# A change to a kernel

A Trainium2 kernel in raw Bass. Each change is traced through the code before it is run; then its result is given, and at the end why.

## The kernel

This version passes the check below. Parts that the changes do not touch are left out, as marked.

~~~python
from contextlib import ExitStack
import concourse.bass as bass
from concourse import mybir
ALU = mybir.AluOpType
ACT = mybir.ActivationFunctionType
F32 = mybir.dt.float32
BF16 = mybir.dt.bfloat16
U16 = mybir.dt.uint16
AX_X = mybir.AxisListType.X
P = 128
TB = 512
DMA = 16
EPS = 1e-5
Q_PART = (0, 0, 1, 0, 2, 1)
K_PART = (0, 1, 0, 2, 0, 1)
ALIBI = 4
def project(nc, dram, T, C, H):
    NT = T // TB
    KC = C // P
    MQK = 2 * C // P
    SUB = TB // P
    D = C // H
    G = H // 4
    SCALE = float(D) ** -0.5
    assert NT % 2 == 0 and 2 * D == 32
    with ExitStack() as ctx:
        def sb(name, shape, dt):
            return ctx.enter_context(nc.sbuf_tensor(name, shape, dt))
        def sem(name):
            return ctx.enter_context(nc.semaphore(name))
        xT = sb("xT", [P, 2, KC, TB], F32)
        w_qkv = sb("w_qkv", [P, KC, 3 * C], F32)
        b_qk = sb("b_qk", [P, MQK], F32)
        b_qk_scaled = sb("b_qk_scaled", [P, MQK], F32)
        b_v = sb("b_v", [P, C], F32)
        full = sb("full", [P, 2, TB], F32)
        rest = sb("rest", [P, 2, TB], F32)
        parts = sb("parts", [P, 4, 3, TB], BF16)
        v_ones = sb("v_ones", [P, 2, SUB, G, 4, 2, D], F32)
        qk_psum = ctx.enter_context(nc.psum_tensor("qk_psum", [P, MQK, TB], F32))
        v_psum = ctx.enter_context(nc.psum_tensor("v_psum", [P, SUB // 2, 2, C], F32))
        w_loaded = sem("w_loaded")
        x_loaded = [sem("x_loaded_0"), sem("x_loaded_1")]
        bias_ready = sem("bias_ready")
        ones_ready = sem("ones_ready")
        qk_ready = sem("qk_ready")
        v_ready = sem("v_ready")
        full_ready = sem("full_ready")
        step_done = sem("step_done")
        parts_ready = sem("parts_ready")
        parts_stored = [sem(f"parts_stored_{i}") for i in range(4)]
        v_sb_ready = sem("v_sb_ready")
        v_stored = [sem("v_stored_0"), sem("v_stored_1")]
        waits_passed = sem("waits_passed")
        block = ctx.enter_context(nc.Block())
        @block.sync
        def _(sp):
# ... lines 58 to 68 stand in the diff
            pe.wait_ge(w_loaded, 3 * DMA)
            with pe.Fori(0, NT // 2) as i:
                for u in range(2):
                    pe.wait_ge(x_loaded[u], DMA * i + DMA)
                    for m in range(MQK):
                        pe.wait_ge(full_ready, 2 * MQK * i + MQK * u + m + 1)
                        for k in range(KC):
                            mm = nc.tensor.matmul(qk_psum[:, m, :], w_qkv[:, k, m * P:(m + 1) * P],
                                                  xT[:, u, k, :], start=k == 0, stop=k == KC - 1)
                        mm.then_inc(qk_ready, 1)
                    pe.wait_ge(v_sb_ready, 2 * i + u + 1)
                    for s in range(SUB):
                        for k in range(KC):
                            mm = nc.tensor.matmul(v_psum[:, s // 2, s % 2, :], xT[:, u, k, s * P:(s + 1) * P],
                                                  w_qkv[:, k, 2 * C:3 * C], start=k == 0, stop=k == KC - 1)
                    mm.then_inc(v_ready, 1)
        @block.scalar
        def _(act):
            act.sem_inc(full_ready, MQK)
            act.wait_ge(bias_ready, 1)
            with act.Fori(0, NT // 2) as i:
                for u in range(2):
                    for m in range(MQK):
                        n = MQK * u + m
# ... lines 93 to 99 stand in the diff
                                             bias=b_qk_scaled[:, m:m + 1], scale=scale).then_inc(full_ready, 1)
        @block.vector
        def _(dve):
            dve.sem_inc(parts_ready, 2)
            dve.sem_inc(v_sb_ready, 1)
            nc.vector.memset(v_ones[:], 1.0).then_inc(ones_ready, 1)
            dve.wait_ge(w_loaded, 3 * DMA)
            h = MQK // 2
            nc.vector.tensor_scalar_mul(b_qk_scaled[:, 0:h], b_qk[:, 0:h], SCALE)
            nc.vector.tensor_copy(b_qk_scaled[:, h:MQK], b_qk[:, h:MQK]).then_inc(bias_ready, 1)
            dve.wait_ge(ones_ready, 1)
            with dve.Fori(0, NT // 2) as i:
                for u in range(2):
                    for m in range(MQK):
                        n = MQK * u + m
                        dve.wait_ge(full_ready, 2 * MQK * i + n + 1 + MQK)
                        nc.vector.tensor_sub(rest[:, m % 2], full[:, m % 2], parts[:, m, 0]).then_inc(step_done, 1)
                        dve.wait_ge(step_done, 4 * MQK * i + 2 * n + 1)
                        nc.vector.tensor_copy(parts[:, m, 1], rest[:, m % 2]).then_inc(step_done, 1)
# ... lines 119 to 125 stand in the diff
                            v_psum[:, s // 2, s % 2, :].rearrange("p (h d) -> p h d", d=D),
                            b_v[:].rearrange("p (h d) -> p h d", d=D))
# ... lines 128 to 173 stand in the diff
    SUB = TB // P
    D = C // H
# ... lines 176 to 195 stand in the diff
        def ps(name, shape, dt):
            return ctx.enter_context(nc.psum_tensor(name, shape, dt))
# ... lines 198 to 204 stand in the diff
        ident = sb("ident", [P, P], BF16)
        chunk_max = sb("chunk_max", [P, NT, 16, 4], F32)
        row_max = sb("row_max", [P, NT, 16], F32)
        neg_parts = sb("neg_parts", [P, NT, 2, 16], BF16)
        neg_rows = sb("neg_rows", [32, NT, P], BF16)
        acc = sb("acc", [P, 2, TB], F32)
        recip = sb("recip", [P, 2, TB], F32)
        recip_y = sb("recip_y", [P, 2, TB], F32)
        y_out = sb("y_out", [P, 2, TB], F32)
        max_psum = ps("max_psum", [P, 2, 2 * TB], F32)
        score_psum = ps("score_psum", [P, SLOTS, TB], F32)
# ... lines 216 to 226 stand in the diff
        max_loaded = sem("max_loaded")
        scores_ready = sem("scores_ready")
        exp_done = sem("exp_done")
        pv_done = sem("pv_done")
        acc_copied = sem("acc_copied")
        norm_step = sem("norm_step")
        norm_ready = sem("norm_ready")
        y_ready = sem("y_ready")
        y_stored = [sem("y_stored_0"), sem("y_stored_1")]
        waits_passed = sem("waits_passed")
        block = ctx.enter_context(nc.Block())
        def load_q(sp, g, c):
            sp.dma_start(Qs[0:ALIBI, c], dram["alibi_q"].rearrange("(g j) r (n t) -> g n r j t", j=4, t=TB)[g, c]
                         ).then_inc(q_loaded[c], DMA)
# ... lines 241 to 391 stand in the diff
                    nc.vector.tensor_scalar_mul(neg_parts[:, tb, 0], row_max[:, tb], -1.0).then_inc(small_done, 1)
                    dve.wait_ge(small_done, small + 2)
# ... lines 394 to 441 stand in the diff
    KC = C // P
    KF = F // P
    G = H // 4
    D = C // H
    with ExitStack() as ctx:
        def sb(name, shape, dt):
            return ctx.enter_context(nc.sbuf_tensor(name, shape, dt))
        def ps(name, shape, dt):
            return ctx.enter_context(nc.psum_tensor(name, shape, dt))
        def sem(name):
            return ctx.enter_context(nc.semaphore(name))
        w_proj = sb("w_proj", [P, G, C], F32)
        b_proj = sb("b_proj", [P, C], F32)
        w1 = sb("w1", [P, KC, F], F32)
        w2 = sb("w2", [P, KC, F], F32)
        w3 = sb("w3", [P, KF, F], F32)
        w4 = sb("w4", [P, KF, F], F32)
        w5 = sb("w5", [P, KF, C], F32)
        scales = sb("scales", [P, 4, KF], F32)
        s5 = sb("s5", [P, C], F32)
        ident = sb("ident_f", [P, P], F32)
        minus_half = sb("minus_half", [P, SUB], F32)
        yT = sb("yT", [P, G, TB], F32)
        x = sb("x", [P, SUB, C], F32)
        z = sb("z", [P, SUB, C], F32)
        x1 = sb("x1", [P, SUB, C], F32)
        out_sb = sb("out_sb", [P, SUB, C], F32)
        x1T = sb("x1T", [P, KC, TB], F32)
        gate = sb("gate", [P, 2, TB], F32)
        hid = sb("hid", [P, 2, KF, TB], F32)
        stats = sb("stats", [P, SUB, 6], F32)
        moments = sb("moments", [P, SUB, 2], F32)
        var_eps = sb("var_eps", [P, SUB], F32)
        rstd = sb("rstd", [P, SUB], F32)
        row_psum = ps("row_psum", [P, 2, TB], F32)
        hid_psum = ps("hid_psum", [P, 4, TB], F32)
        w_loaded = sem("w_loaded_f")
        zeroed = sem("zeroed")
        y_loaded = sem("y_loaded")
        x_loaded = sem("x_loaded_f")
        proj_ready = sem("proj_ready")
        z_ready = sem("z_ready")
        stat_step = sem("stat_step")
        var_ready = sem("var_ready")
        rstd_ready = sem("rstd_ready")
        x1_ready = sem("x1_ready")
        turned = sem("turned")
        x1T_ready = sem("x1T_ready")
        hid_ready = sem("hid_ready")
        gate_ready = sem("gate_ready")
        up_ready = sem("up_ready")
        gelu_ready = sem("gelu_ready")
        down_ready = sem("down_ready")
        z2_ready = sem("z2_ready")
        sum_step = sem("sum_step")
        out_ready = sem("out_ready")
        out_stored = sem("out_stored")
        waits_passed = sem("waits_passed")
        block = ctx.enter_context(nc.Block())
        HT = 4 * KF
        W_DMAS = 4 + 1 + 5 + 2 + 1
        @block.sync
        def _(sp):
            sp.wait_ge(zeroed, 1)
            for j in range(4):
                sp.dma_start(w_proj[32 * j:32 * j + D], dram["w_proj"].rearrange("(g j d) n -> j d g n", j=4, d=D)[j]
                             ).then_inc(w_loaded, DMA)
            sp.dma_start(b_proj[:], dram["b_proj"]).then_inc(w_loaded, DMA)
            sp.dma_start(ident[:], dram["ident_f"]).then_inc(w_loaded, DMA)
            for w, name in ((w1, "w1T"), (w2, "w2T"), (w3, "h1T"), (w4, "h2T"), (w5, "w3T")):
                sp.dma_start(w[:], dram[name].rearrange("(k p) n -> p k n", p=P)).then_inc(w_loaded, DMA)
            sp.dma_start(scales[:], dram["scales"]).then_inc(w_loaded, DMA)
            sp.dma_start(s5[:], dram["s5"]).then_inc(w_loaded, DMA)
            with sp.Fori(0, NT) as i:
                sp.wait_ge(proj_ready, SUB * i)
                sp.dma_start(yT[:], dram["yT"].rearrange("g p (n t) -> n p g t", t=TB)[i]).then_inc(y_loaded, DMA)
                sp.wait_ge(z_ready, SUB * i)
                sp.dma_start(x[:], dram["x"].rearrange("(n s p) c -> n p s c", s=SUB, p=P)[i]).then_inc(x_loaded, DMA)
        @block.gpsimd
        def _(pool):
# ... lines 522 to 524 left out
            dst = dram["out"].rearrange("(n s p) c -> n p s c", s=SUB, p=P)
            with pool.Fori(0, NT) as i:
# ... lines 527 to 530 left out
                pool.sem_inc(waits_passed, 1)
# ... lines 532 to 534 left out
        def _(pe):
            pe.wait_ge(w_loaded, W_DMAS * DMA)
            with pe.Fori(0, NT) as i:
                pe.wait_ge(y_loaded, DMA * i + DMA)
                for s in range(SUB):
# ... lines 540 to 543 left out
                    for g in range(G):
                        mm = nc.tensor.matmul(row_psum[:, s % 2, 0:C], yT[:, g, s * P:(s + 1) * P], w_proj[:, g, :],
                                              start=g == 0, stop=g == G - 1)
                    mm.then_inc(proj_ready, 1)
                pe.wait_ge(z_ready, SUB * i + SUB)
                for s in range(SUB):
                    pe.wait_ge(x1_ready, SUB * i + s + 1)
                    for k in range(KC):
                        mm = nc.tensor.transpose(row_psum[:, k, s * P:(s + 1) * P], x1[:, s, k * P:(k + 1) * P], ident[:])
                mm.then_inc(turned, 1)
                pe.wait_ge(x1T_ready, KC * i + KC)
                for m in range(KF):
                    for t, w in enumerate((w1, w2)):
# ... lines 557 to 561 left out
                        for k in range(KC):
                            mm = nc.tensor.matmul(hid_psum[:, n % 4, :], w[:, k, m * P:(m + 1) * P], x1T[:, k, :],
                                                  start=k == 0, stop=k == KC - 1)
                        mm.then_inc(hid_ready, 1)
                for lay, w in enumerate((w3, w4)):
                    src = hid[:, lay]
                    for m in range(KF):
# ... lines 569 to 573 left out
                        for k in range(KF):
# ... lines 575 to 578 left out
                            mm = nc.tensor.matmul(hid_psum[:, n % 4, :], w[:, k, m * P:(m + 1) * P], src[:, k, :],
                                                  start=k == 0, stop=k == KF - 1)
                        mm.then_inc(hid_ready, 1)
                for s in range(SUB):
                    if s >= 2:
                        pe.wait_ge(z2_ready, SUB * i + s - 1)
                    for k in range(KF):
                        if s == 0:
                            pe.wait_ge(gelu_ready, 2 * KF * i + KF + k + 1)
                        mm = nc.tensor.matmul(row_psum[:, s % 2, 0:C], hid[:, 0, k, s * P:(s + 1) * P], w5[:, k, :],
                                              start=k == 0, stop=k == KF - 1)
                    mm.then_inc(down_ready, 1)
        @block.scalar
        def _(act):
            act.wait_ge(w_loaded, W_DMAS * DMA)
            with act.Fori(0, NT) as i:
                act.wait_ge(turned, i + 1)
                for k in range(KC):
                    nc.scalar.activation(x1T[:, k], row_psum[:, k], ACT.Copy).then_inc(x1T_ready, 1)
# ... lines 598 to 612 left out
        def _(dve):
            dve.wait_ge(w_loaded, W_DMAS * DMA)
            with dve.Fori(0, NT) as i:
                def layer_norm(src, dst, ready, half):
                    base = 2 * SUB * 2 * i + 2 * SUB * half
                    for s in range(SUB):
                        nc.vector.bn_stats(stats[:, s], src[:, s]).then_inc(stat_step, 1)
                    dve.wait_ge(stat_step, base + SUB)
                    dve.sem_inc(waits_passed, 1)
# ... lines 622 to 626 left out
                    for s in range(SUB):
                        nc.vector.tensor_scalar(dst[:, s], src[:, s], moments[:, s, 0:1], rstd[:, s:s + 1],
                                                ALU.subtract, ALU.mult).then_inc(ready, 1)
                dve.wait_ge(x_loaded, DMA * i + DMA)
# ... lines 631 to 640 left out
                for m in range(KF):
                    dve.wait_ge(gate_ready, KF * i + m + 1)
                    dve.wait_ge(hid_ready, HT * i + 2 * m + 2)
                    nc.vector.scalar_tensor_tensor(out=hid[:, 0, m], in0=hid_psum[:, (2 * m + 1) % 4],
                                                   scalar=scales[:, 1, m:m + 1], in1=gate[:, m % 2],
                                                   op0=ALU.mult, op1=ALU.mult).then_inc(up_ready, 1)
# ... lines 647 to 656 left out
def build(nc, dram, T, C, H, F):
    project(nc, dram, T, C, H)
    attention(nc, dram, T, C, H)
    ffn(nc, dram, T, C, H, F)
def kernel(**inputs):
# ... lines 662 to 666 left out
    T, C = x.shape
    H = 16
# ... lines 669 to 679 left out
    alibi_k = np.stack([pos % 128, pos - pos % 128, np.ones(T), np.ones(T)])
    alibi_q = np.stack([slope + 0 * pos, slope + 0 * pos, -slope * (pos % 128), -slope * (pos - pos % 128)], axis=1)
    future = np.where(np.arange(128)[None, :] > np.arange(128)[:, None], -1e30, 0.0)
    arrays = {
        "x": x,
        "xT": np.ascontiguousarray(x.T),
# ... lines 686 to 698 left out
        "ident": bf16_bits(np.eye(128)),
        "future": bf16_bits(future),
        "alibi_k": bf16_bits(alibi_k),
# ... lines 702 to 704 left out
    dram = {}
    for name, a in arrays.items():
        ap = nc.dram_tensor(name + "_dram", a.shape, _mybir.dt.from_np(a.dtype), kind="ExternalInput").ap()
        dram[name] = ap.bitcast(_mybir.dt.bfloat16) if a.dtype == np.uint16 else ap
    dram["parts"] = nc.dram_tensor("parts_dram", (3, 2 * C, T), _mybir.dt.bfloat16, kind="Internal").ap()
    dram["v_ones"] = nc.dram_tensor("v_ones_dram", (H // 4, 128, T // 128, 128), _mybir.dt.float32, kind="Internal").ap()
    dram["yT"] = nc.dram_tensor("yT_dram", (H // 4, 128, T), _mybir.dt.float32, kind="Internal").ap()
    dram["out"] = nc.dram_tensor("out_dram", (T, C), _mybir.dt.float32, kind="ExternalOutput").ap()
    build(nc, dram, T, C, H, F)
    r = run_bass_kernel_spmd(nc, [{k + "_dram": v for k, v in arrays.items()}], core_ids=[0])
    return r.results[0]["out_dram"].reshape(1, T, C)
~~~

## The check

Each version is built for the chip and then run in the instruction-level simulator with its race detector on. The run must end, and the outputs must be finite and agree with the reference within bounds. A version can fail by a data race, a semaphore race, a deadlock, NaN or inf, wrong values, a read of memory that it has not written, or a refusal by the build. The simulator fills memory that was never written with NaN and refuses most reads of bytes that still belong to an earlier tile.

## Change 1, to the kernel above

~~~diff
--- before.py
+++ after.py
@@ -58,11 +58,26 @@
             sp.dma_start(w_qkv[:], dram["w_attn"].rearrange("(k p) n -> p k n", p=P)).then_inc(w_loaded, DMA)
             sp.dma_start(b_qk[:], dram["b_qk"]).then_inc(w_loaded, DMA)
             sp.dma_start(b_v[:], dram["b_v"]).then_inc(w_loaded, DMA)
-            x_src = dram["xT"].rearrange("(k p) (n t) -> n p k t", p=P, t=TB)
+            for stored in (*parts_stored, *v_stored):
+                sp.sem_inc(stored, 1)
+            part_dst = dram["parts"].rearrange("c (m p) (n t) -> n m p c t", p=P, t=TB)
+            v_dst = dram["v_ones"].rearrange("g p (n s) e -> n g p s e", s=SUB)
             with sp.Fori(0, NT // 2) as i:
                 for u in range(2):
-                    sp.wait_ge(v_ready, 2 * i + u + 1)
-                    sp.dma_start(xT[:, u], x_src[2 * i + u]).then_inc(x_loaded[u], DMA)
+                    for m in range(MQK):
+                        sp.wait_ge(parts_ready, 2 * MQK * i + MQK * u + m + 3)
+                        sp.sem_inc(waits_passed, 1)
+                        sp.dma_start(part_dst[2 * i + u, m], parts[:, m]).then_inc(parts_stored[m], DMA)
+                    sp.wait_ge(v_sb_ready, 2 * i + u + 2)
+                    sp.sem_inc(waits_passed, 1)
+                    for g in range(G):
+                        sp.dma_start(v_dst[2 * i + u, g],
+                                     v_ones[:, u, :, g].rearrange("p s j c d -> p s (j c d)")
+                                     ).then_inc(v_stored[u], DMA)
+            for m in range(MQK):
+                sp.wait_ge(parts_stored[m], DMA * NT + 1)
+            for u in range(2):
+                sp.wait_ge(v_stored[u], DMA * G * NT // 2 + 1)
         @block.tensor
         def _(pe):
             pe.sem_inc(v_ready, 2)
@@ -93,7 +108,7 @@
                         scale = SCALE if m < MQK // 2 else 1.0
                         act.wait_ge(qk_ready, 2 * MQK * i + n + 1)
                         act.wait_ge(parts_ready, 2 * MQK * i + n + 1)
-                        act.wait_ge(parts_stored[m], 2 * DMA * i + DMA * u)
+                        act.wait_ge(parts_stored[m], 2 * DMA * i + DMA * u + 1)
                         nc.scalar.activation(full[:, m % 2], qk_psum[:, m, :], ACT.Identity,
                                              bias=b_qk_scaled[:, m:m + 1], scale=scale)
                         nc.scalar.activation(parts[:, m, 0], qk_psum[:, m, :], ACT.Identity,
@@ -119,7 +134,7 @@
                         dve.wait_ge(step_done, 4 * MQK * i + 2 * n + 2)
                         nc.vector.tensor_sub(parts[:, m, 2], rest[:, m % 2], parts[:, m, 1]).then_inc(parts_ready, 1)
                     dve.wait_ge(v_ready, 2 * i + u + 3)
-                    dve.wait_ge(v_stored[u], DMA * G * i)
+                    dve.wait_ge(v_stored[u], DMA * G * i + 1)
                     for s in range(SUB):
                         add = nc.vector.tensor_add(
                             v_ones[:, u, s, :, :, 0, :].rearrange("p g j d -> p (g j) d"),
@@ -128,46 +143,47 @@
                     add.then_inc(v_sb_ready, 1)
         @block.gpsimd
         def _(pool):
-            part_dst = dram["parts"].rearrange("c (m p) (n t) -> n m p c t", p=P, t=TB)
-            v_dst = dram["v_ones"].rearrange("g p (n s) e -> n g p s e", s=SUB)
+            x_src = dram["xT"].rearrange("(k p) (n t) -> n p k t", p=P, t=TB)
             with pool.Fori(0, NT // 2) as i:
                 for u in range(2):
-                    for m in range(MQK):
-                        pool.wait_ge(parts_ready, 2 * MQK * i + MQK * u + m + 3)
-                        pool.sem_inc(waits_passed, 1)
-                        pool.dma_start(part_dst[2 * i + u, m], parts[:, m]).then_inc(parts_stored[m], DMA)
-                    pool.wait_ge(v_sb_ready, 2 * i + u + 2)
+                    pool.wait_ge(v_ready, 2 * i + u + 1)
                     pool.sem_inc(waits_passed, 1)
-                    for g in range(G):
-                        pool.dma_start(v_dst[2 * i + u, g],
-                                       v_ones[:, u, :, g].rearrange("p s j c d -> p s (j c d)")
-                                       ).then_inc(v_stored[u], DMA)
-            for m in range(MQK):
-                pool.wait_ge(parts_stored[m], DMA * NT)
-            for u in range(2):
-                pool.wait_ge(v_stored[u], DMA * G * NT // 2)
+                    pool.dma_start(xT[:, u], x_src[2 * i + u]).then_inc(x_loaded[u], DMA)
 def plan(NT, SUB):
     LEAD = 3
-    steps = [(tb, sb) for tb in range(NT) for sb in range(SUB * (tb + 1))]
-    first_step = [SUB * SUB * 0 + sum(SUB * (b + 1) for b in range(tb)) for tb in range(NT + 1)]
-    chunks = [-(-(tb + 1) // 2) for tb in range(NT)]
-    units = [(tb, u, j, c) for tb in range(NT) for c in range(chunks[tb]) for u in range(SUB) for j in range(4)]
-    last_unit = [sum(16 * chunks[b] for b in range(tb + 1)) for tb in range(NT)]
-    width = [min(8, SUB * tb + u + 1 - 8 * c) for tb, u, _, c in units]
-    total = [0]
-    for w in width:
-        total.append(total[-1] + w)
-    units_before = []
-    for n in range(len(steps) + 1):
-        tb = max([b for b in range(NT) if first_step[b] - LEAD <= n], default=0)
-        if tb == NT - 1:
-            units_before.append(len(units))
-            continue
-        a, b = first_step[tb] - LEAD, first_step[tb + 1] - LEAD
-        done, due = total[last_unit[tb]], total[last_unit[tb + 1]]
-        goal = done + (due - done) * (n - a) / (b - a)
-        units_before.append(next(k for k in range(len(total)) if total[k] >= goal - 1e-9))
-    return steps, first_step, chunks, units, last_unit, units_before
+    PE_COLUMN, DVE_COLUMN, DVE_FIXED = 1 / 2.4, 1 / 0.96, 60.0
+    steps = [(p, tb, s) for p in range(2) for tb in range(NT) for s in range(SUB * (tb + 1))]
+    first_step = [n for n, (_, _, s) in enumerate(steps) if s == 0] + [len(steps)]
+    chunks = [-(-SUB * (tb + 1) // 8) for tb in range(NT)]
+    ring, unit_left = [], []
+    late = []
+    for p in range(2):
+        for tb in range(NT):
+            for c in range(chunks[tb]):
+                for u in range(SUB):
+                    for j in range(4):
+                        if len(late) and late[0][0] == len(ring):
+                            ring.append(("turn", late.pop(0)[1]))
+                        last = (c, u, j) == (chunks[tb] - 1, SUB - 1, 3)
+                        ring.append(("unit", (p, tb, u, j, c, last)))
+            late.append((len(ring) + 2, NT * p + tb))
+    ring.append(("turn", late.pop(0)[1]))
+    ring_before, r, pe, dve = [], 0, 0.0, 0.0
+    for n in range(len(steps)):
+        start = r
+        due = max(ring.index(("turn", k)) + 1 for k in range(2 * NT) if first_step[k] <= n + LEAD)
+        while r < len(ring) and (r < due or dve <= pe + 1000):
+            kind, what = ring[r]
+            if kind == "unit":
+                w = min(8, SUB * what[1] + what[2] + 1 - 8 * what[4]) * P
+                pe = max(pe, dve - 2000) + w * PE_COLUMN
+                dve = max(dve, pe) + w * DVE_COLUMN + DVE_FIXED
+            r += 1
+        ring_before.append((start, r))
+        _, tb, s = steps[n]
+        pe += 8 * PE_COLUMN * (TB - P * max(0, s - SUB * tb))
+    assert r == len(ring)
+    return steps, first_step, chunks, ring, ring_before
 def attention(nc, dram, T, C, H):
     NT = T // TB
     NB = T // P
@@ -176,20 +192,12 @@
     G = H // 4
     QK_ROWS = ALIBI + len(Q_PART) * D
     ROWS = QK_ROWS + 2
-    steps, first_step, chunks, units, last_unit, units_before = plan(NT, SUB)
-    NSTEP, NTILE, NUNIT = len(steps), 4 * len(steps), len(units) + NT
+    steps, first_step, chunks, ring, ring_before = plan(NT, SUB)
+    NSTEP, NTILE, NRING, NTB = len(steps), 4 * len(steps), len(ring), 2 * NT
     SLOTS = 3
     PSLOTS = 12
-    assert NTILE % SLOTS == 0 and NTILE % PSLOTS == 0 and NUNIT % 2 == 0 and ROWS <= P
-    ring = []
-    for k, unit in enumerate(units):
-        for tb in range(NT):
-            if k == last_unit[tb] + 2:
-                ring.append(("turn", tb))
-        ring.append(("unit", k))
-    ring.append(("turn", NT - 1))
-    place = {what: r for r, what in enumerate(ring)}
-    ring_before = [place[("unit", k)] if k < len(units) else len(ring) for k in units_before]
+    LAG = 2
+    assert NTILE % SLOTS == 0 and NTILE % PSLOTS == 0 and NRING % 2 == 0 and ROWS <= P
     with ExitStack() as ctx:
         def sb(name, shape, dt):
             return ctx.enter_context(nc.sbuf_tensor(name, shape, dt))
@@ -198,7 +206,7 @@
         def sem(name):
             return ctx.enter_context(nc.semaphore(name))
         Qs = sb("Qs", [P, NT, 4, TB], BF16)
-        Ks = sb("Ks", [P, NT, 4, TB], BF16)
+        Ks = sb("Ks", [P, 2, NT, 4, TB], BF16)
         Vs = sb("Vs", [P, NB, 4, 2 * D], F32)
         probs = sb("probs", [P, PSLOTS, TB], F32)
         future = sb("future", [P, P], BF16)
@@ -216,11 +224,10 @@
         y_psum = ps("y_psum", [P, TB], F32)
         const_loaded = sem("const_loaded")
         q_loaded = [sem(f"q_loaded_{c}") for c in range(NT)]
-        k_loaded = [sem(f"k_loaded_{c}") for c in range(NT)]
+        k_loaded = [[sem(f"k_loaded_{p}_{c}") for c in range(NT)] for p in range(2)]
         v_loaded = [sem(f"v_loaded_{c}") for c in range(NT)]
         ring_ready = sem("ring_ready")
         ring_free = sem("ring_free")
-        chunks_done = sem("chunks_done")
         small_done = sem("small_done")
         neg_ready = sem("neg_ready")
         neg_rows_ready = sem("neg_rows_ready")
@@ -241,151 +248,174 @@
             for n, part in enumerate(Q_PART):
                 src = dram["parts"][part].rearrange("(a g j d) (n t) -> a g n d j t", a=2, j=4, d=D, t=TB)
                 sp.dma_start(Qs[ALIBI + n * D:ALIBI + (n + 1) * D, c], src[0, g, c]).then_inc(q_loaded[c], DMA)
-        def load_k(sp, g, c):
+        def load_k(sp, g, p, c):
             for n, part in enumerate(K_PART):
                 src = dram["parts"][part].rearrange("(a g j d) (n t) -> a g n d j t", a=2, j=4, d=D, t=TB)
-                sp.dma_start(Ks[ALIBI + n * D:ALIBI + (n + 1) * D, c], src[1, g, c]).then_inc(k_loaded[c], DMA)
+                sp.dma_start(Ks[ALIBI + n * D:ALIBI + (n + 1) * D, p, c], src[1, g, c]).then_inc(k_loaded[p][c], DMA)
         def load_v(sp, g, c):
             sp.dma_start(Vs[:, SUB * c:SUB * (c + 1)].rearrange("p s j e -> p s (j e)"),
                          dram["v_ones"][g, :, SUB * c:SUB * (c + 1), :]).then_inc(v_loaded[c], DMA)
         Q_DMAS, K_DMAS = 1 + len(Q_PART), len(K_PART)
+        CONST_DMAS = 2 + 4 * 2 * 2
         @block.sync
         def _(sp):
             sp.dma_start(ident[:], dram["ident"]).then_inc(const_loaded, DMA)
             sp.dma_start(future[:], dram["future"]).then_inc(const_loaded, DMA)
-            for j in range(4):
-                sp.dma_start(Ks[0:ALIBI, :, j], dram["alibi_k"].rearrange("r (n t) -> r n t", t=TB)
-                             ).then_inc(const_loaded, DMA)
-                sp.dma_start(Ks[QK_ROWS:ROWS, :, j], dram["alibi_k"][2:4].rearrange("r (n t) -> r n t", t=TB)
-                             ).then_inc(const_loaded, DMA)
+            for p in range(2):
+                for j in range(4):
+                    sp.dma_start(Ks[0:ALIBI, p, :, j], dram["alibi_k"].rearrange("r (n t) -> r n t", t=TB)
+                                 ).then_inc(const_loaded, DMA)
+                    sp.dma_start(Ks[QK_ROWS:ROWS, p, :, j], dram["alibi_k"][2:4].rearrange("r (n t) -> r n t", t=TB)
+                                 ).then_inc(const_loaded, DMA)
             for c in range(NT):
                 load_q(sp, 0, c)
-                load_k(sp, 0, c)
+                load_k(sp, 0, 0, c)
                 load_v(sp, 0, c)
-            with sp.Fori(0, G - 1) as g:
+            for c in range(NT):
+                load_k(sp, 1, 1, c)
+            def next_q(i, p, g):
                 for c in range(NT):
-                    sp.wait_ge(scores_ready, NTILE * g + 4 * first_step[c + 1])
-                    load_q(sp, g + 1, c)
+                    sp.wait_ge(scores_ready, NTILE * i + 4 * first_step[NT * p + c + 1])
+                    load_q(sp, g, c)
+            def next_v(i, p, g):
                 for c in range(NT):
-                    n = first_step[NT - 1] + SUB * (c + 1)
-                    sp.wait_ge(scores_ready, NTILE * g + 4 * n)
-                    load_k(sp, g + 1, c)
-                    sp.wait_ge(pv_done, NSTEP * g + n + 3)
-                    load_v(sp, g + 1, c)
+                    n = first_step[NT * p + NT - 1] + SUB * (c + 1)
+                    sp.wait_ge(pv_done, NSTEP * i + n + PSLOTS // 4)
+                    load_v(sp, g, c)
+            with sp.Fori(0, G // 2 - 1) as i:
+                next_q(i, 0, 2 * i + 1)
+                next_v(i, 0, 2 * i + 1)
+                for c in range(NT):
+                    load_k(sp, 2 * i + 2, 0, c)
+                next_q(i, 1, 2 * i + 2)
+                next_v(i, 1, 2 * i + 2)
+                for c in range(NT):
+                    load_k(sp, 2 * i + 3, 1, c)
+            next_q(G // 2 - 1, 0, G - 1)
+            next_v(G // 2 - 1, 0, G - 1)
         @block.tensor
         def _(pe):
-            pe.sem_inc(pv_done, 3)
-            pe.wait_ge(const_loaded, 10 * DMA)
-            def max_unit(g, r):
-                kind, k = ring[r]
-                pe.wait_ge(ring_free, NUNIT * g + r + 1)
+            pe.sem_inc(pv_done, PSLOTS // 4)
+            pe.wait_ge(const_loaded, CONST_DMAS * DMA)
+            def ring_entry(i, r):
+                kind, what = ring[r]
+                pe.wait_ge(ring_free, NRING * i + r + 1)
                 if kind == "turn":
-                    pe.wait_ge(neg_ready, NT * g + k + 1)
+                    pe.wait_ge(neg_ready, NTB * i + what + 1)
                     nc.tensor.transpose(max_psum[0:32, r % 2, 0:P // 2].bitcast(BF16),
-                                        neg_parts[:, k].rearrange("p c n -> p (c n)"), ident[:]).then_inc(ring_ready, 1)
+                                        neg_parts[:, what % NT].rearrange("p c n -> p (c n)"), ident[:]
+                                        ).then_inc(ring_ready, 1)
                     return
-                tb, u, j, c = units[k]
-                if k == 0 or units[k - 1][0] != tb:
-                    pe.wait_ge(q_loaded[tb], Q_DMAS * DMA * g + Q_DMAS * DMA)
-                    pe.wait_ge(k_loaded[tb], K_DMAS * DMA * g + K_DMAS * DMA)
+                p, tb, u, j, c, _ = what
+                if (u, j, c) == (0, 0, 0):
+                    pe.wait_ge(q_loaded[tb], Q_DMAS * DMA * (2 * i + p + 1))
+                    pe.wait_ge(k_loaded[p][tb], K_DMAS * DMA * (i + 1))
                 q_block = Qs[0:QK_ROWS, tb, j, u * P:(u + 1) * P]
                 end = (SUB * tb + u + 1) * P
                 for s in range(8 * P * c, min(8 * P * (c + 1), end), TB):
                     w = min(TB, end - s)
                     diag = s + w == end
                     out = max_psum[:, r % 2, s - 8 * P * c:s - 8 * P * c + w]
-                    mm = nc.tensor.matmul(out, q_block, Ks[0:QK_ROWS, s // TB, j, 0:w], start=True, stop=not diag)
+                    mm = nc.tensor.matmul(out, q_block, Ks[0:QK_ROWS, p, s // TB, j, 0:w], start=True, stop=not diag)
                     if diag:
                         mm = nc.tensor.matmul(out[:, w - P:w], ident[:], future[:], start=False, stop=True)
                 mm.then_inc(ring_ready, 1)
-            def score_tile(g, n, j):
-                tb, s = steps[n]
+            def score_tile(i, n, j):
+                p, tb, s = steps[n]
                 skip = max(0, s - SUB * tb) * P
                 e = 4 * n + j
                 out = score_psum[:, e % SLOTS, 0:TB - skip]
                 diag = s >= SUB * tb
-                pe.wait_ge(exp_done, NTILE * g + e + 1)
-                mm = nc.tensor.matmul(out, Ks[0:ROWS, s // SUB, j, (s % SUB) * P:(s % SUB + 1) * P],
+                pe.wait_ge(exp_done, NTILE * i + e + 1)
+                mm = nc.tensor.matmul(out, Ks[0:ROWS, p, s // SUB, j, (s % SUB) * P:(s % SUB + 1) * P],
                                       Qs[0:ROWS, tb, j, skip:TB], start=True, stop=not diag)
                 if diag:
                     mm = nc.tensor.matmul(out[:, 0:P], future[:], ident[:], start=False, stop=True)
                 mm.then_inc(scores_ready, 1)
-            def weigh(g, n):
-                tb, s = steps[n]
+            def weigh(i, n):
+                p, tb, s = steps[n]
                 skip = max(0, s - SUB * tb) * P
                 if s == 0:
-                    pe.wait_ge(acc_copied, NT * g + tb + 1)
+                    pe.wait_ge(acc_copied, NTB * i + NT * p + tb + 1)
                 if s == SUB * tb:
-                    pe.wait_ge(v_loaded[tb], DMA * g + DMA)
-                pe.wait_ge(exp_done, NTILE * g + 4 * n + 4 + SLOTS)
+                    pe.wait_ge(v_loaded[tb], DMA * (2 * i + p + 1))
+                pe.wait_ge(exp_done, NTILE * i + 4 * n + 4 + SLOTS)
                 for j in range(4):
                     mm = nc.tensor.matmul(y_psum[32 * j:32 * j + 32, skip:TB], Vs[:, s, j, :],
                                           probs[:, (4 * n + j) % PSLOTS, 0:TB - skip],
                                           start=s == 0, stop=s == SUB * (tb + 1) - 1)
                 mm.then_inc(pv_done, 1)
-            with pe.Fori(0, G) as g:
-                for r in range(ring_before[0]):
-                    max_unit(g, r)
+            with pe.Fori(0, G // 2) as i:
                 for n in range(NSTEP):
-                    tb, s = steps[n]
-                    a, b = ring_before[n], ring_before[n + 1]
-                    mid = (a + b + 1) // 2
+                    p, tb, s = steps[n]
+                    a, b = ring_before[n]
+                    mid = (a + b + 1) // 2 if n else b
+                    for r in range(a, mid):
+                        ring_entry(i, r)
                     if s == 0:
-                        pe.wait_ge(max_loaded, 2 * DMA * NT * g + 2 * DMA * (tb + 1))
-                    score_tile(g, n, 0)
-                    score_tile(g, n, 1)
-                    for r in range(a, mid):
-                        max_unit(g, r)
-                    if n:
-                        weigh(g, n - 1)
-                    score_tile(g, n, 2)
+                        pe.wait_ge(max_loaded, 2 * DMA * (NTB * i + NT * p + tb + 1))
+                    score_tile(i, n, 0)
+                    score_tile(i, n, 1)
+                    if n >= LAG:
+                        weigh(i, n - LAG)
+                    score_tile(i, n, 2)
                     for r in range(mid, b):
-                        max_unit(g, r)
-                    score_tile(g, n, 3)
-                weigh(g, NSTEP - 1)
+                        ring_entry(i, r)
+                    score_tile(i, n, 3)
+                for n in range(NSTEP - LAG, NSTEP):
+                    weigh(i, n)
         @block.scalar
         def _(act):
             act.sem_inc(exp_done, SLOTS)
             act.sem_inc(acc_copied, 1)
-            def take_sums(g, tb):
-                act.wait_ge(pv_done, NSTEP * g + first_step[tb + 1] + 3)
-                if tb >= 2:
-                    act.wait_ge(y_ready, NT * g + tb - 1)
-                else:
-                    act.wait_ge(y_ready, NT * g)
-                nc.scalar.activation(acc[:, tb % 2], y_psum[:], ACT.Copy).then_inc(acc_copied, 1)
-            with act.Fori(0, G) as g:
+            for b in range(2):
+                act.sem_inc(y_stored[b], 1)
+            y_dst = dram["yT"].rearrange("g p (n t) -> g n p t", t=TB)
+            def store_y(i, k):
+                act.wait_ge(y_ready, NTB * i + k + 3)
+                act.dma_start(y_dst[2 * i + k // NT, k % NT], y_out[:, k % 2]).then_inc(y_stored[k % 2], DMA)
+            def take_sums(i, k):
+                act.wait_ge(pv_done, NSTEP * i + first_step[k + 1] + PSLOTS // 4)
+                act.wait_ge(y_ready, NTB * i + k + 1)
+                nc.scalar.activation(acc[:, k % 2], y_psum[:], ACT.Copy).then_inc(acc_copied, 1)
+                if k >= 2:
+                    store_y(i, k - 2)
+            with act.Fori(0, G // 2) as i:
                 for n in range(NSTEP):
-                    tb, s = steps[n]
+                    p, tb, s = steps[n]
                     skip = max(0, s - SUB * tb) * P
-                    act.wait_ge(pv_done, NSTEP * g + n + 1)
+                    act.wait_ge(pv_done, NSTEP * i + n + 1)
                     for j in range(4):
                         e = 4 * n + j
-                        act.wait_ge(scores_ready, NTILE * g + e + 1)
+                        act.wait_ge(scores_ready, NTILE * i + e + 1)
                         nc.scalar.activation(probs[:, e % PSLOTS, 0:TB - skip], score_psum[:, e % SLOTS, 0:TB - skip],
                                              ACT.Exp).then_inc(exp_done, 1)
-                    if s == 0 and tb > 0:
-                        take_sums(g, tb - 1)
-                take_sums(g, NT - 1)
+                    if s == LAG - 1 and n >= LAG:
+                        take_sums(i, NT * p + tb - 1)
+                take_sums(i, NTB - 1)
+                store_y(i, NTB - 2)
+                store_y(i, NTB - 1)
+            for b in range(2):
+                act.wait_ge(y_stored[b], DMA * NT * (G // 2) + 1)
         @block.vector
         def _(dve):
             dve.sem_inc(ring_free, 2)
-            def reduce_unit(g, r):
-                kind, k = ring[r]
-                dve.wait_ge(ring_ready, NUNIT * g + r + 1)
+            def reduce_entry(i, r):
+                kind, what = ring[r]
+                dve.wait_ge(ring_ready, NRING * i + r + 1)
                 if kind == "turn":
-                    nc.vector.tensor_copy(neg_rows[:, k], max_psum[0:32, r % 2, 0:P // 2].bitcast(BF16)
+                    nc.vector.tensor_copy(neg_rows[:, what % NT], max_psum[0:32, r % 2, 0:P // 2].bitcast(BF16)
                                           ).then_inc(neg_rows_ready, 1)
-                    dve.wait_ge(neg_rows_ready, NT * g + k + 1)
+                    dve.wait_ge(neg_rows_ready, NTB * i + what + 1)
                     dve.sem_inc(ring_free, 1)
                     return
-                tb, u, j, c = units[k]
+                p, tb, u, j, c, last = what
                 w = min(8 * P, (SUB * tb + u + 1 - 8 * c) * P)
                 nc.vector.reduce_max(chunk_max[:, tb, 4 * j + u, c:c + 1], max_psum[:, r % 2, 0:w], AX_X
                                      ).then_inc(ring_free, 1)
-                if k + 1 == last_unit[tb]:
-                    small = 2 * (NT * g + tb)
-                    dve.wait_ge(ring_free, NUNIT * g + r + 3)
+                if last:
+                    small = 2 * (NTB * i + NT * p + tb)
+                    dve.wait_ge(ring_free, NRING * i + r + 3)
                     nc.vector.reduce_max(row_max[:, tb], chunk_max[:, tb, :, 0:chunks[tb]], AX_X
                                          ).then_inc(small_done, 1)
                     dve.wait_ge(small_done, small + 1)
@@ -394,48 +424,41 @@
                     nc.vector.scalar_tensor_tensor(out=neg_parts[:, tb, 1], in0=row_max[:, tb], scalar=-1.0,
                                                    in1=neg_parts[:, tb, 0], op0=ALU.mult, op1=ALU.subtract
                                                    ).then_inc(neg_ready, 1)
-            def norm(g, tb):
-                dve.wait_ge(acc_copied, NT * g + tb + 2)
-                nc.vector.reciprocal(recip[:, tb % 2], acc[:, tb % 2]).then_inc(norm_step, 1)
-                dve.wait_ge(norm_step, NT * g + tb + 1)
+            def norm(i, k):
+                dve.wait_ge(acc_copied, NTB * i + k + 2)
+                nc.vector.reciprocal(recip[:, k % 2], acc[:, k % 2]).then_inc(norm_step, 1)
+                dve.wait_ge(norm_step, NTB * i + k + 1)
                 dve.sem_inc(waits_passed, 1)
-                nc.vector.stream_shuffle(recip_y[:, tb % 2], recip[:, tb % 2],
-                                         [D + i % D for i in range(32)]).then_inc(norm_ready, 1)
-            with dve.Fori(0, G) as g:
-                for r in range(ring_before[0]):
-                    reduce_unit(g, r)
+                nc.vector.stream_shuffle(recip_y[:, k % 2], recip[:, k % 2],
+                                         [D + r % D for r in range(32)]).then_inc(norm_ready, 1)
+            with dve.Fori(0, G // 2) as i:
                 for n in range(NSTEP):
-                    tb, s = steps[n]
-                    for r in range(ring_before[n], ring_before[n + 1]):
-                        reduce_unit(g, r)
-                    if s == 1 and tb > 0:
-                        norm(g, tb - 1)
-                norm(g, NT - 1)
+                    p, tb, s = steps[n]
+                    for r in range(*ring_before[n]):
+                        reduce_entry(i, r)
+                    if s == LAG and n >= 4:
+                        norm(i, NT * p + tb - 1)
+                norm(i, NTB - 1)
         @block.gpsimd
         def _(pool):
-            y_dst = dram["yT"].rearrange("g p (n t) -> g n p t", t=TB)
-            def send_max(g, tb):
-                pool.wait_ge(neg_rows_ready, NT * g + tb + 1)
+            pool.sem_inc(y_ready, 2)
+            def send_max(i, k):
+                pool.wait_ge(neg_rows_ready, NTB * i + k + 1)
                 pool.sem_inc(waits_passed, 1)
                 for part in range(2):
-                    pool.dma_start(Qs[QK_ROWS + part:QK_ROWS + part + 1, tb].rearrange("p j t -> p (j t)"),
-                                   neg_rows[16 * part:16 * part + 16, tb]).then_inc(max_loaded, DMA)
-            def scale_y(g, tb):
-                pool.wait_ge(norm_ready, NT * g + tb + 1)
-                pool.wait_ge(y_stored[tb % 2], DMA * (NT // 2) * g + DMA * (tb // 2))
-                nc.gpsimd.tensor_tensor(y_out[:, tb % 2], acc[:, tb % 2], recip_y[:, tb % 2], ALU.mult
+                    pool.dma_start(Qs[QK_ROWS + part:QK_ROWS + part + 1, k % NT].rearrange("p j t -> p (j t)"),
+                                   neg_rows[16 * part:16 * part + 16, k % NT]).then_inc(max_loaded, DMA)
+            def scale_y(i, k):
+                pool.wait_ge(norm_ready, NTB * i + k + 1)
+                pool.wait_ge(y_stored[k % 2], DMA * (NT * i + k // 2) + 1)
+                nc.gpsimd.tensor_tensor(y_out[:, k % 2], acc[:, k % 2], recip_y[:, k % 2], ALU.mult
                                         ).then_inc(y_ready, 1)
-                pool.wait_ge(y_ready, NT * g + tb + 1)
-                pool.sem_inc(waits_passed, 1)
-                pool.dma_start(y_dst[g, tb], y_out[:, tb % 2]).then_inc(y_stored[tb % 2], DMA)
-            with pool.Fori(0, G) as g:
-                send_max(g, 0)
-                for tb in range(1, NT):
-                    send_max(g, tb)
-                    scale_y(g, tb - 1)
-                scale_y(g, NT - 1)
-            for b in range(2):
-                pool.wait_ge(y_stored[b], DMA * G * NT // 2)
+            with pool.Fori(0, G // 2) as i:
+                send_max(i, 0)
+                for k in range(1, NTB):
+                    send_max(i, k)
+                    scale_y(i, k - 1)
+                scale_y(i, NTB - 1)
 def ffn(nc, dram, T, C, H, F):
     NT = T // TB
     SUB = TB // P
~~~

### Trace

1. The diff, in order.
- project, sync: the x loads leave; the `parts` and `v_ones` stores arrive. `parts_stored` and `v_stored` each get a seed of 1.
- project, scalar/vector: the waits on those semaphores gain 1.
- project, gpsimd: now only the x loads into `xT[:, u]`.
- `plan`: the ring spans two head groups and is modelled in time.
- attention: `Ks` gains a dimension of 2, `LAG = 2`, loops run `G // 2` trips, y stores move to scalar, `y_ready` is seeded with 2 and `y_stored` with 1.

2. Sizes. `2 * D == 32` and `H = 16` give D = 16, C = 256, G = 4, MQK = 4. T is not printed. `NTILE % SLOTS == 0` in the old code needs 8·NT(NT+1) divisible by 3, so an even NT can be 2, 6 or 8. The four columns of `chunk_max` bound NT by 8 and fit T = 4096, where the last block has 4 chunks. NT = 8 is used below, with NT = 2 noted apart.

3. Does the x load overwrite `xT` too early? `pe.sem_inc(v_ready, 2)` gives 2. Gpsimd waits for `2 * i + u + 1`: 1 and 2 at once, then 3, which needs tile 0 finished. Slot 0 is thus reused only after its reader. Closed.

4. Are seeded DMA semaphores ambiguous? Scalar's first wait on `parts_stored[m]` is 1, met by sync's `sp.sem_inc(stored, 1)`. The next is 17, then 33. A second store of the same m needs `parts_ready` from a tile that scalar started after the earlier wait, so one DMA per semaphore is in flight. `v_stored[u]` waits for all G·i stores plus 1. The ends are `DMA * NT + 1` and `DMA * G * NT // 2 + 1`, the totals. The Trainium skill says a DMA semaphore must be 0 at first DMA use; here it is 1. Every printed threshold includes that 1 plus complete multiples of 16, so the counts agree. Whether a builder check objects to the seed stays a residual risk.

5. The ring for NT = 8. `-(-SUB * (tb + 1) // 8)` gives 1,1,2,2,3,3,4,4, so 320 units per group. The ring has 640 + 16 = 656 entries, which is even. Turn 0 is at index 18, turn 1 at 35, and the last turn is appended at 655. `first_step` is 0, 4, 12, ..., 112, 144, ..., 288. NTILE = 1152 is divisible by 3 and 12.

6. Can the ring run ahead of Q? Group p = 1, block tb needs `Q_DMAS * DMA * (2 * i + p + 1)`, and sync issues that load after `4 * first_step[tb + 1]` scores. The first p = 1 units precede turn 7, due at n = 109, and need only steps 0..3. The p = 1, tb = 7 units need all 144 steps of p = 0; turn 14 makes them due near n = 225. The time model could draw them earlier: vector work per group is about 301 us, PE ring work 113 us and PE step work 225 us, so the ring leads the steps by about a factor 1.2. Those units start at about 1.77 groups of ring, near 1.48 groups of steps, past 1. Closed for NT = 8.
With NT = 2 it does not close: turn 1 (index 35) is due at n = 1, behind p = 1 units 33 and 34, whose Q load waits for 16 scores. PE would stop there. The input length decides this and is not printed.

7. Does sync overwrite K or V early? Ring and scores of p read `Ks[..., p, ...]`. `load_k(sp, 2 * i + 2, 0, c)` follows `next_v(i, 0, ...)`, whose last wait is `pv_done` at NSTEP·i + 144 + 3. With the seed 3 that is all 144 weighings of p = 0, after its scores and maxima on PE. V chunk c waits for weighing through its last use in block NT - 1. Trips: i = 0 loads g1 (Q, V), K g2, Q and V g2, K g3; the tail loads Q and V g3. All four groups are covered. K waits are `K_DMAS * DMA * (i + 1)`, matching one load per slot and trip. `CONST_DMAS` = 2 + 16 = 18, matching the printed starts.

8. The lag over `probs`. Scalar at step n waits `pv_done` n + 1, meaning weighings 0..n-3. PE does `weigh(i, n - LAG)` in step n, so weighing n-3 falls in step n-1. Twelve slots hold three steps. PE needs exp of step n-3 for weighing n-3, already reachable with three score slots. No cycle; the tail loop finishes the last two.

9. `y_psum` and `acc`. For a block starting at F, scalar takes the previous sums after step F+1's exps; they need weighing F-1, which PE does in step F+1. PE's next `start` is weighing F in step F+2, behind `acc_copied`. `take_sums(k)` waits `y_ready` k + 1, so scaling k-2 has read `acc[k % 2]` and `recip_y[k % 2]`. The vector norm comes at F+2 after that step's ring entries, so it cannot hold up what PE needs first.

10. y store. `store_y(k - 2)` waits `y_ready` NTB·i + (k-2) + 3: the seed 2 plus its own scaling. `scale_y(k)` waits `DMA * (NT * i + k // 2) + 1`, exactly the earlier stores of that parity. Scalar issues store k-2 right after copying sums k, so pool's wait is fed. The end wait 16·8·2 + 1 = 257 equals 16 stores of one parity plus the seed. The store names a DRAM destination and SBUF source on a HWDGE issuer, which the Trainium skill allows.

11. `max_loaded` and `neg_rows`. Could two sends share the count while PE waits? Sends k and k+1 are separated by `scale_y(i, k - 1)`, which depends on weighing after PE passed the wait for k. For k = 0 and 1 nothing separates them on gpsimd. At n = 0 `due` is 19, and the modelled vector time is then over 1000 ahead of PE, so r stops at 19; turn 1 falls in step 1, after PE's step-0 wait. Ordered. Overwrite of `neg_rows[:, what % NT]` in p = 1 follows a Q load that followed the old scores, hence the old `max_loaded` wait. The same chain protects the two max rows of `Qs`.

12. Space. `Ks` grows by 32 KiB at NT = 8. With Qs 32, probs 24, Vs 16 and the four y buffers 16, the sum is near 160 KiB, far below 208. PSUM is unchanged at 8 banks.

13. Weighing. The riskiest new access is the early ring read of `Qs` for p = 1; `pe.wait_ge(q_loaded[tb], Q_DMAS * DMA * (2 * i + p + 1))` orders it, and at NT = 8 the step positions keep that wait reachable. All printed counts agree. The forecast is a pass; the main doubts are a short input that would hang PE, and the seeded DMA semaphores.

Verdict before the run: it passes the check (chance of passing: 75 in 100).

### Result

The version passed the check.

## Why change 1 passed

A near version deadlocked:

~~~text
DeadlockException: Deadlock detected!
simulate(): machine quiescent with 8 timeline(s) still parked — deadlock:
  Core 0: PE waits for PL, PL waits for DVE, DVE waits for PE.
  The program has branches, so an instruction said to be still to come may never run.
  Core 0: PE is stuck at I-20586 (FusedRegOps, just before kernel.py:332): max_loaded (Sem156) is 0 and must be >= 32. PL I-19613 (DMACopy, kernel.py:451) would add 16, but comes 1 instruction after I-19612, where PL is stuck; 31 more instructions would add to it.
[cut]
~~~

From that version to this one:

~~~diff
--- before.py
+++ after.py
@@ -172,9 +172,7 @@
     for n in range(len(steps)):
         start = r
-        while r < len(ring):
+        due = max(ring.index(("turn", k)) + 1 for k in range(2 * NT) if first_step[k] <= n + LEAD)
+        while r < len(ring) and (r < due or dve <= pe + 1000):
             kind, what = ring[r]
-            k = what if kind == "turn" else NT * what[0] + what[1]
-            if first_step[k] > n + LEAD and dve > pe + 1000:
-                break
             if kind == "unit":
                 w = min(8, SUB * what[1] + what[2] + 1 - 8 * what[4]) * P
~~~

The easiest break is PE's wait at the start of a block: `pe.wait_ge(max_loaded, 2 * DMA * (NTB * i + NT * p + tb + 1))`, which is 32 for block 0. Those 32 increments come from gpsimd's two copies of `neg_rows`, which need the vector copy of ring entry ("turn", 0), which needs PE's transpose. PE must therefore have emitted the turn before the wait.

The code fixes this with `due = max(ring.index(("turn", k)) + 1 ...)` and `r < due or dve <= pe + 1000`. At NT = 8 turn 0 is index 18, so `due` is 19 at n = 0, and `mid = ... if n else b` puts all of those entries ahead of the wait.

The near version judged each entry by its own block. Entries 16 and 17 are block 1 units standing before turn 0; `first_step[1]` is 4, above 0 + 3. With the modelled vector time over 1000 ahead it breaks there, and turn 0 falls to a later step. Its message shows that ring: PE waits for `max_loaded`, 0 of 32, PL waits for DVE, DVE for PE. The missing turn is turn 0: the printed threshold equals 32 only for block 0 of the first trip, and the first send to `max_loaded` waits for the first turn's copy. The rule comes from the code: an engine must issue what its own wait depends on before that wait.

The trace in hindsight. The forecast was right. Step 11 holds the deciding number, `due` 19 at n = 0, but uses it only to keep two sends apart; step 6 asks whether the ring runs too far ahead, while the near version failed by its turn coming too late. Step 13 therefore names the `q_loaded` wait and never states that turn 0 must precede the `max_loaded` wait.

Steps 2, 5 and 6 assumed NT = 8, as T is left out. The message supports it: 1 + 31 adding instructions make 32, or 2 × 16 sends per trip. The NT = 2 stop in step 6 is not run. The DMA-semaphore seed of step 4 passed the simulator; for the chip that stays open.

To carry over. When a static schedule interleaves producer entries with consumer steps on one engine, check that the entry feeding each wait is emitted before it, including foreign entries queued ahead of it that an early break could stop on.
